# A change to a kernel

A Trainium2 kernel in raw Bass. Each change is traced through the code before it is run; then its result is given, and at the end why.

## The inputs

The reference program's inputs, by name, type and shape:

~~~text
L0_attn_x: float32 [8, 512, 128]
L0_attn_Wkqv: float32 [4, 128, 384]
L0_attn_Wm1: float32 [4, 128, 256]
L0_attn_bm1: float32 [4, 256]
L0_attn_Wm2: float32 [4, 128, 128]
L0_attn_bm2: float32 [4, 128]
L0_attn_gn_g: float32 [4, 128]
L0_attn_gn_b: float32 [4, 128]
L0_attn_Wf1: float32 [4, 128, 256]
L0_attn_bf1: float32 [4, 256]
L0_attn_Wf2: float32 [4, 256, 128]
L0_attn_bf2: float32 [4, 128]
L0_attn_ln_g: float32 [4, 128]
L0_attn_ln_b: float32 [4, 128]
L0_ffn_Wg: float32 [8, 128]
L0_ffn_We: float32 [8, 128, 128]
L0_ffn_be: float32 [8, 128]
~~~

## The kernel

This version passes the check below. Parts that the changes do not touch are left out, as marked.

~~~python
from contextlib import ExitStack
import concourse.bass as bass
from concourse import mybir
F32 = mybir.dt.float32
F32R = mybir.dt.float32r
ALU = mybir.AluOpType
ACT = mybir.ActivationFunctionType
AX = mybir.AxisListType
P = 128
EPS = 1e-5
AUG = P + 2
B1A, B1G, HALF_B1G, B2, GN_G, GN_B, BF1A, BF1B, BF2, LN_G, LN_B = range(11)
MIX, FEED, FINISH = slice(B1A, GN_G), slice(GN_G, LN_G), slice(LN_G, LN_B + 1)
def retention_moe(nc, x, Wkqv, Wm1, bm1, Wm2, bm2, gn_g, gn_b, Wf1, bf1, Wf2, bf2, ln_g, ln_b,
                  Wg, We, be, constants, out):
    NB, S, D = x.shape
    L = Wkqv.shape[0]
    E = Wg.shape[0]
    C = S // P
    ITEMS = NB * L
    CHUNKS = NB * C
    CE = C * E
    HALF = E // 2
    BATCH = NB // 2
    RC = BATCH * C
    assert D == P and C == 4 and ITEMS == CHUNKS and RC * E == P
    ctx = ExitStack()
    with ctx:
        def sb(name, *shape, dtype=F32):
            return ctx.enter_context(nc.sbuf_tensor(name, list(shape), dtype))
        def bank(name):
            return ctx.enter_context(nc.psum_tensor(name, [P, 512], F32))
        def sem(name):
            return ctx.enter_context(nc.semaphore(name))
        const = sb("const", P, 2 * P + C + E * E)
        ident, causal = const[:, 0:P], const[:, P:2 * P]
        row_norm = const[:, 2 * P:2 * P + C]
        norms = row_norm.rearrange("p (b c) -> p b c", b=2)
        earlier = const[:, 2 * P + C:]
# ... lines 40 to 43 left out
        wm2_raw = sb("wm2_raw", P, L, D)
        wf1_raw = sb("wf1_raw", P, L, 2 * D)
        wf2_raw = sb("wf2_raw", P, L, 2, D)
        kqv_t = sb("kqv_t", P, 2, 3 * D)
# ... lines 48 to 57 left out
        a_w = sb("a_w", P, D)
        b_w = sb("b_w", P, 2, 2 * D, dtype=F32R)
        w2_w = sb("w2_w", P, D)
        ln_w = sb("ln_w", P, 2, D)
        f1_w = sb("f1_w", P, 2, 2 * D, dtype=F32R)
        f2_w = sb("f2_w", P, 2, D)
        mix_p = sb("mix_p", P, 4)
        feed_p = sb("feed_p", P, 5)
        finish_p = sb("finish_p", P, 2)
# ... lines 67 to 73 left out
        den = sb("den", P, 3, 2, 2)
        o_tok = sb("o_tok", P, C, D)
        ot = sb("ot", P, 2, S, dtype=F32R)
        tanh_g = sb("tanh_g", P, S)
        a_in = sb("a_in", P, S)
        gated = sb("gated", P, S)
# ... lines 80 to 94 left out
        zt = sb("zt", P, S)
        z_tok = sb("z_tok", P, C, D)
        ln_stats = sb("ln_stats", P, C, 6)
        ln_mv = sb("ln_mv", P, C, 2)
        ln_var = sb("ln_var", P, C)
        ln_rstd = sb("ln_rstd", P, C)
# ... lines 101 to 122 left out
        sum_one = sb("sum_one", P, D)
        X1, X2, Y1, Y2, Z1, Z2 = (bank(b) for b in ("X1", "X2", "Y1", "Y2", "Z1", "Z2"))
        O = ctx.enter_context(nc.psum_tensor("O", [P, 2, 512], F32))
        X3, M1 = O[:, 0, :], O[:, 1, :]
        o_sums = O[:, :, 0:2 * AUG].rearrange("p b (c a) -> p b c a", c=2)
        def several(kind, names):
            return [kind(name) for name in names.split()]
        consts_in, kqv_in, wm1_in, w_in, rows_in, gate_in, experts_in, be_in, bc_in, ones_set = several(
            sem, "consts_in kqv_in wm1_in w_in rows_in gate_in experts_in be_in bc_in ones_set")
        turned, turned_set, folded, folded_set, params_t, params_set, gate_t, gate_set, expert_t, expert_rounded, expert_set = several(
            sem, "turned turned_set folded folded_set params_t params_set gate_t gate_set expert_t expert_rounded expert_set")
# ... lines 134 to 143 left out
        gt_set, past_one, past_two, past_set, scores_set = several(sem, "gt_set past_one past_two past_set scores_set")
        den_one, den_set, inv_set, o_set = several(sem, "den_one den_set inv_set o_set")
        ot_done, ot_set, gate_done, a_done, tanh_set, a_set, gated_set, mixed_set, mixed_done = several(
            sem, "ot_done ot_set gate_done a_done tanh_set a_set gated_set mixed_set mixed_done")
        gn_stats, gn_aggr, gn_means, gn_mean, gn_dev, gn_parts, gn_var, gn_veps, gn_rstd, gn_scale, gn_coef = several(
            sem, "gn_stats gn_aggr gn_means gn_mean gn_dev gn_parts gn_var gn_veps gn_rstd gn_scale gn_coef")
        gn_done, y_set, f1a_done, f1b_done, gelu_a, gelu_b, f2_done, z_set = several(
            sem, "gn_done y_set f1a_done f1b_done gelu_a gelu_b f2_done z_set")
        z_turned, ln_stats_set, ln_aggr, ln_veps, ln_rs, norm_set, h_turned, ht_set, scaled_set, ha_set = several(
            sem, "z_turned ln_stats_set ln_aggr ln_veps ln_rs norm_set h_turned ht_set scaled_set ha_set")
        a_loaded, mix_loaded, feed_loaded, finish_loaded = several(
            sem, "a_loaded mix_loaded feed_loaded finish_loaded")
        result_set = sem("result_set")
        z_tok_set, ln_off_set, weights_set, b_rounded, b_set, f1_rounded, f1_set, ot_parts, y_rounded, y_rest, chunk_rounded = several(
            sem, "z_tok_set ln_off_set weights_set b_rounded b_set f1_rounded f1_set ot_parts y_rounded y_rest chunk_rounded")
        class Item:
            def __init__(self, n, layer, count):
                self.n, self.k, self.layer, self.layers, self.count = n, n % NB, layer, layer + 1, count
            last = property(lambda self: self.count(self.n))
            now = property(lambda self: self.count(self.n + 1))
            next = property(lambda self: self.count(self.n + 1 + NB))
        def slots(eng, numbers, slot, turn=None):
            counts = {}
            def count(items):
                if items not in counts:
                    counts[items] = items if turn is None else eng.snap(NB * turn + items)
                return counts[items]
            def at(j):
                if turn is None and not 0 <= j < ITEMS:
                    return None
                return Item(j, j // NB if turn is None else turn + j // NB, count)
            for n in numbers:
                slot(n, at)
        def full_slots(eng, slot):
            with eng.Fori(0, L - 1) as turn:
                slots(eng, range(3, 3 + NB), slot, turn)
            slots(eng, range(ITEMS - NB + 3, ITEMS + 3), slot)
        def last_layer(item):
            return isinstance(item.layer, int) and item.layer == L - 1
        block = ctx.enter_context(nc.Block())
        @block.sync
        def _(sp):
# ... lines 186 to 200 left out
            sp.dma_start(wm2_raw[:, :, :], Wm2.rearrange("l p n -> p l n")).then_inc(w_in, 16)
            sp.dma_start(wf1_raw[:, :, :], Wf1.rearrange("l p n -> p l n")).then_inc(w_in, 16)
            sp.dma_start(wf2_raw[:, :, :, :], Wf2.rearrange("l (h p) n -> p l h n", h=2)).then_inc(w_in, 16)
            sp.wait_ge(ones_set, 1)
            for j in range(P // E):
                sp.dma_start(expert_b[E * j:E * j + E, j % C], be).then_inc(be_in, 16)
# ... lines 207 to 213 left out
        def _(pe):
            def product(dst, weights, moving):
                pe.matmul(dst, weights(0), moving(0), start=True, stop=False)
                pe.matmul(dst, weights(1), moving(0), start=False, stop=False)
                return pe.matmul(dst, weights(0), moving(1), start=False, stop=True)
            def turn_kqv(l):
                if l >= 2:
                    pe.wait_ge(turned_set, l - 1)
                for j in range(3):
                    mm = pe.transpose((X1, X2)[l % 2][:, j * D:(j + 1) * D], kqv_raw[:, l, j * D:(j + 1) * D], ident)
                mm.then_inc(turned, 1)
            def fold(l):
                pe.wait_ge(turned_set, l + 1)
                if l >= 2:
                    pe.wait_ge(folded_set, l - 1)
                bank, w = (X3, M1)[l % 2], kqv_t[:, l % 2]
                pe.matmul(bank[:, 0:D], w[:, D:2 * D], w[:, 0:D], start=True, stop=True)
                pe.matmul(bank[:, D:3 * D], w[:, 2 * D:], wm1_raw[:, l, :], start=True, stop=True).then_inc(folded, 1)
            def take_in(k):
                pe.wait_ge(ha_set, k + 1)
                if k >= 2:
                    pe.wait_ge(xnt_set, k - 1)
                for c in range(C):
                    mm = pe.transpose((Y1, Y2)[k % 2][:, c * P:(c + 1) * P], ha[:, k, c, 0:D], ident)
                mm.then_inc(h_turned, 1)
            def ask_gate(k):
                pe.wait_ge(xnt_set, k + 1)
                batch, j = divmod(k, BATCH)
                for c in range(C):
                    mm = pe.matmul((Z1, Z2)[batch][:, (j * C + c) * E:(j * C + c + 1) * E],
                                   xnt[:, k * C + c, :], gate_w[:, :], start=True, stop=True)
                if j == BATCH - 1:
                    mm.then_inc(logits_done, 1)
            def route_biases(batch, slot_before):
                pe.wait_ge(gt_set, slot_before + 1)
# ... lines 249 to 253 left out
                pe.transpose(X1[:, 0:P], route[:, batch * RC:(batch + 1) * RC, :].rearrange("p c e -> p (c e)"),
                             ident).then_inc(route_turned, 1)
                pe.wait_ge(route_t_set, batch + 1)
                if not batch:
# ... lines 258 to 271 left out
            pe.wait_ge(gate_in, 16)
            pe.transpose(Z2[:, 0:E], gate_rows[:, :], ident[0:E, 0:E]).then_inc(gate_t, 1)
            take_in(0)
            turn_kqv(2)
            fold(1)
            take_in(1)
            pe.wait_ge(gate_set, 1)
            ask_gate(0)
            turn_kqv(3)
            fold(2)
            take_in(2)
            ask_gate(1)
            fold(3)
            take_in(3)
            ask_gate(2)
            pe.wait_ge(rows_in, 16 * 10)
            pe.transpose(Z2[:, 0:10 * L], rows[:, :], ident[0:10 * L, 0:10 * L]).then_inc(params_t, 1)
            take_in(4)
            ask_gate(3)
            pe.wait_ge(params_set, 1)
            for k in range(5, NB):
                take_in(k)
                ask_gate(k - 1)
            pe.wait_ge(experts_in, 16)
            pe.wait_ge(folded_set, L)
            for e in range(E):
                mm = pe.transpose((X3, M1)[e // HALF][:, e % HALF * D:(e % HALF + 1) * D], expert_rows[:, e, :], ident)
            mm.then_inc(expert_t, 1)
            ask_gate(NB - 1)
            pe.wait_ge(expert_set, 1)
            def slot(n, at):
                mine, mixing, feeding, finishing = at(n), at(n - 1), at(n - 2), at(n - 3)
                if mine:
                    k = mine.k
                    if k == 0:
                        pe.wait_ge(a_loaded, mine.layers)
                    pe.wait_ge(ht_set, mine.now)
                    if finishing:
                        pe.wait_ge(prod_a, finishing.now)
                    pe.matmul(X1[:, :], a_w[:, :], ht[:, k, :], start=True, stop=True).then_inc(g_done, 1)
                if mine:
                    pe.wait_ge(ha_set, mine.now)
                    if finishing:
                        pe.wait_ge(prod_b, finishing.now)
                    for c in range(C - 1):
                        mm = pe.matmul(X2[:, c * AUG:c * AUG + D + 1], ha[:, k, c, 0:D], ha[:, k, c, 0:D + 1],
                                       start=True, stop=True)
                    mm.then_inc(gram_done, 1)
                if mixing:
                    pe.wait_ge(o_set, mixing.now)
                    for c in range(C):
                        mm = pe.transpose(Y2[:, c * P:(c + 1) * P], o_tok[:, c, :], ident)
                    mm.then_inc(ot_done, 1)
                if mine:
                    pe.wait_ge(gt_set, mine.now)
                    for c in range(C):
                        mm = pe.matmul(X3[:, c * P:(c + 1) * P], ht[:, k, c * P:(c + 1) * P], gt[:, c * P:(c + 1) * P],
                                       start=True, stop=True)
                    mm.then_inc(scores_done, 1)
                if feeding:
                    pe.wait_ge(chunk_set, feeding.now)
                    if not mine:
                        pe.wait_ge(prod_a, finishing.now)
                    product(X1[:, :], lambda part: chunk_t[:, feeding.k % 2, part, :],
                            lambda part: expert_w[:, part, 0:HALF * D]).then_inc(experts_a, 1)
                if mixing:
                    if mixing.k == 0:
                        pe.wait_ge(mix_loaded, mixing.layers)
                        pe.wait_ge(b_set, mixing.layers)
                    pe.wait_ge(ot_parts, mixing.now)
                    product(Y2[:, :], lambda part: b_w[:, part, D:], lambda part: ot[:, part, :]).then_inc(gate_done, 1)
                    if feeding:
                        pe.wait_ge(gn_done, feeding.now)
                    product(Y1[:, :], lambda part: b_w[:, part, 0:D], lambda part: ot[:, part, :]).then_inc(a_done, 1)
                if feeding:
                    if mine:
                        pe.wait_ge(past_set, mine.now)
                    else:
                        pe.wait_ge(prod_b, finishing.now)
                    product(X2[:, :], lambda part: chunk_t[:, feeding.k % 2, part, :],
                            lambda part: expert_w[:, part, HALF * D:]).then_inc(experts_b, 1)
                    if feeding.k == 0:
                        pe.wait_ge(feed_loaded, feeding.layers)
                        pe.wait_ge(f1_set, feeding.layers)
                    pe.wait_ge(y_rounded, feeding.now)
                    rounded, rest = y_parts[:, 0, :], y_parts[:, 1, :]
                    pe.matmul(Z2[:, :], f1_w[:, 0, D:], rounded, start=True, stop=False)
                    pe.matmul(Z2[:, :], f1_w[:, 1, D:], rounded, start=False, stop=False)
                    if finishing:
                        pe.wait_ge(z_tok_set, finishing.now)
                    pe.matmul(Z1[:, :], f1_w[:, 0, 0:D], rounded, start=True, stop=False)
                    pe.matmul(Z1[:, :], f1_w[:, 1, 0:D], rounded, start=False, stop=False)
                    pe.wait_ge(y_rest, feeding.now)
                    pe.matmul(Z2[:, :], f1_w[:, 0, D:], rest, start=False, stop=True).then_inc(f1b_done, 1)
                    pe.matmul(Z1[:, :], f1_w[:, 0, 0:D], rest, start=False, stop=True).then_inc(f1a_done, 1)
                if mixing:
                    pe.wait_ge(mixed_set, mixing.now)
                    pe.matmul(Y1[:, :], w2_w[:, :], mixed[:, :], start=True, stop=True).then_inc(mixed_done, 1)
                if feeding:
                    pe.wait_ge(gelu_b, feeding.now)
                    pe.matmul(Z2[:, :], f2_w[:, 1, :], gelu[:, 1, :], start=True, stop=False)
                    pe.wait_ge(gelu_a, feeding.now)
                    pe.matmul(Z2[:, :], f2_w[:, 0, :], gelu[:, 0, :], start=False, stop=True).then_inc(f2_done, 1)
                if finishing and not last_layer(finishing):
                    pe.wait_ge(norm_set, finishing.now)
                    for c in range(C):
                        mm = pe.transpose(Z1[:, c * P:(c + 1) * P], norm[:, c, :], ident)
                    mm.then_inc(h_turned, 1)
                if mixing:
                    pe.wait_ge(gn_means, mixing.now)
                    pe.matmul(Y2[:, 0:1], mean_of[:, :], gn_m[:, :], start=True, stop=True).then_inc(gn_mean, 1)
                if mine:
                    pe.wait_ge(past_set, mine.now)
                    pe.wait_ge(scores_set, mine.now)
                    for c in range(C):
                        dst = o_sums[:, c // 2, c % 2, 0:D + 1]
                        mm = pe.matmul(dst, scores[:, c * P:(c + 1) * P], ha[:, k, c, 0:D + 1],
                                       start=True, stop=(c == 0))
                        if c:
                            mm = pe.matmul(dst, gt[:, c * P:(c + 1) * P], past[:, c - 1, 0:D + 1],
                                           start=False, stop=True)
                    mm.then_inc(o_done, 1)
                if mixing:
                    pe.wait_ge(gn_parts, mixing.now)
                    pe.matmul(Y2[:, 0:1], mean_of[:, :], gn_p[:, :], start=True, stop=True).then_inc(gn_var, 1)
                if feeding:
                    if finishing and not last_layer(finishing):
                        pe.wait_ge(ht_set, finishing.next)
                    pe.wait_ge(z_set, feeding.now)
                    for c in range(C):
                        mm = pe.transpose(Z1[:, c * P:(c + 1) * P], zt[:, c * P:(c + 1) * P], ident)
                    mm.then_inc(z_turned, 1)
            slots(pe, [0, 1], slot)
            route_biases(0, 1)
# ... lines 406 to 409 left out
        def _(act):
            def set_kqv(l):
                act.wait_ge(turned, l + 1)
                if l >= 2:
                    act.wait_ge(folded, l - 1)
                act.copy(kqv_t[:, l % 2], (X1, X2)[l % 2][:, 0:3 * D]).then_inc(turned_set, 1)
            def set_folded(l):
                bank = (X3, M1)[l % 2]
                act.wait_ge(folded, l + 1)
                act.mul(a_all[:, l, :], bank[:, 0:D], float(D) ** -0.5)
                act.copy(b_all[:, l, :], bank[:, D:3 * D]).then_inc(folded_set, 1)
            def set_xnt(k):
                bank = (Y1, Y2)[k % 2]
                act.wait_ge(h_turned, k + 1)
                act.copy(ht[:, k, :], bank[:, :]).then_inc(ht_set, 1)
                act.copy(xnt[:, k * C:(k + 1) * C, :].rearrange("p c t -> p (c t)"), bank[:, :]).then_inc(xnt_set, 1)
            def exponents(batch):
                act.wait_ge(less_top, batch + 1)
                act.activation(expo[:, :, :], expo[:, :, :], ACT.Exp).then_inc(expo_set, 1)
            def turn_route(batch):
                act.wait_ge(route_turned, batch + 1)
                if batch:
                    act.wait_ge(bias_done, batch * BATCH)
                act.copy(route_t[:, :], X1[:, 0:P]).then_inc(route_t_set, 1)
            def load_a(item):
                act.wait_ge(g_done, item.last)
                act.copy(a_w[:, :], a_all[:, item.layer, :]).then_inc(a_loaded, 1)
            def load_mix(item):
                if item.n:
                    act.wait_ge(gn_parts, item.last)
                act.copy(b_w[:, 0, :], b_all[:, item.layer, :]).then_inc(b_rounded, 1)
                act.mul(w2_w[:, :], wm2_raw[:, item.layer, :], 0.5)
                act.copy(mix_p[:, :], params[:, MIX, item.layer]).then_inc(mix_loaded, 1)
            def load_feed(item):
                if item.n:
                    act.wait_ge(z_set, item.last)
                act.copy(f1_w[:, 0, :], wf1_raw[:, item.layer, :]).then_inc(f1_rounded, 1)
                act.copy(f2_w[:, :, :], wf2_raw[:, item.layer, :, :])
                act.copy(feed_p[:, :], params[:, FEED, item.layer]).then_inc(feed_loaded, 1)
            def slot(n, at):
                mine, mixing, feeding, finishing = at(n), at(n - 1), at(n - 2), at(n - 3)
                if finishing:
                    act.wait_ge(z_turned, finishing.now)
                    if finishing.n:
                        act.wait_ge(norm_set, finishing.last)
                    act.copy(z_tok[:, :, :].rearrange("p c d -> p (c d)"), Z1[:, :]).then_inc(z_tok_set, 1)
                if mine:
                    act.wait_ge(g_done, mine.now)
                    act.copy(gt[:, :], X1[:, :]).then_inc(gt_set, 1)
                following = at(n + 1)
                if following and following.k == 0:
                    load_a(following)
                if mixing:
                    act.wait_ge(ot_done, mixing.now)
                    act.copy(ot[:, 0, :], Y2[:, :]).then_inc(ot_set, 1)
                if feeding:
                    act.wait_ge(gn_coef, feeding.now)
                    act.activation(gn_out[:, :], Y1[:, :], ACT.Identity, bias=gn_c[:, 0:1],
                                   scale=gn_s[:, 0:1]).then_inc(gn_done, 1)
                if mixing:
                    if mixing.k == 0:
                        act.wait_ge(mix_loaded, mixing.layers)
                    act.wait_ge(gate_done, mixing.now)
                    act.activation(tanh_g[:, :], Y2[:, :], ACT.Tanh, bias=mix_p[:, 2:3], scale=0.5).then_inc(tanh_set, 1)
                if feeding:
                    act.wait_ge(y_set, feeding.now)
                    if finishing:
                        act.wait_ge(f1a_done, finishing.now)
                    act.copy(y_parts[:, 0, :], y[:, feeding.k % 2, :]).then_inc(y_rounded, 1)
                if mixing:
                    act.wait_ge(a_done, mixing.now)
                    act.activation(a_in[:, :], Y1[:, :], ACT.Identity, bias=mix_p[:, 0:1]).then_inc(a_set, 1)
                if feeding:
                    act.wait_ge(f1b_done, feeding.now)
                    act.activation(gelu[:, 1, :], Z2[:, :], ACT.Gelu, bias=feed_p[:, 3:4]).then_inc(gelu_b, 1)
                    act.wait_ge(f1a_done, feeding.now)
                    act.activation(gelu[:, 0, :], Z1[:, :], ACT.Gelu, bias=feed_p[:, 2:3]).then_inc(gelu_a, 1)
                if finishing:
                    act.wait_ge(ln_off_set, finishing.now)
                    if finishing.n:
                        act.wait_ge(scaled_set, finishing.last)
                    for c in range(C):
                        last = act.activation(norm[:, c, :], z_tok[:, c, :], ACT.Identity, bias=ln_off[:, c:c + 1],
                                              scale=ln_rstd[:, c:c + 1])
                    last.then_inc(norm_set, 1)
                if mixing:
                    if n == 1:
                        act.wait_ge(route_set, 1)
                    if finishing:
                        act.wait_ge(experts_b, finishing.now)
                        act.wait_ge(prod_b, finishing.now)
                    act.copy(chunk_t[:, mixing.k % 2, 0, :], xnt[:, mixing.last, :]).then_inc(chunk_rounded, 1)
                    act.copy(chunk_r[:, mixing.k % 2, :], route[:, mixing.last, :]).then_inc(weights_set, 1)
                if finishing and not last_layer(finishing):
                    k = finishing.k
                    if k == 0:
                        act.wait_ge(finish_loaded, finishing.layers)
                    act.wait_ge(h_turned, finishing.next)
                    act.activation(ht[:, k, :], Z1[:, :], ACT.Identity, bias=finish_p[:, 1:2],
                                   scale=finish_p[:, 0:1]).then_inc(ht_set, 1)
                if mine and mine.k == 0:
                    load_mix(mine)
                if mixing and mixing.k == 0:
                    load_feed(mixing)
                if feeding and feeding.k == 0:
                    if feeding.n:
                        act.wait_ge(ha_set, feeding.count(feeding.n + NB))
                        act.wait_ge(ht_set, feeding.count(feeding.n + NB))
                    act.copy(ln_w[:, :, :], ln_bc[:, :, feeding.layer, :])
                    act.copy(finish_p[:, :], params[:, FINISH, feeding.layer]).then_inc(finish_loaded, 1)
            set_kqv(0)
            set_kqv(1)
# ... lines 522 to 543 left out
            for h, half in enumerate((X3, M1)):
                last = act.copy(expert_w[:, 0, h * HALF * D:(h + 1) * HALF * D], half[:, :])
            last.then_inc(expert_rounded, 1)
            act.wait_ge(folded_set, L)
            act.wait_ge(params_set, 1)
# ... lines 549 to 560 left out
        def _(dve):
            dve.memset(ha[:, :, :, D:], 1.0)
            dve.memset(mean_of[:, :], 1.0 / P)
            dve.memset(minus_half[:, :], -0.5)
            dve.memset(expert_b[:, :, :], 0.0).then_inc(ones_set, 1)
            def read_in(k):
                dve.wait_ge(x_loaded[k], 16)
                for c in range(C):
                    last = dve.bn_stats(in_st[:, k, c, :], x_in[:, k, c, :])
                last.then_inc(in_stats, 1)
                dve.wait_ge(in_stats, k + 1)
                for c in range(C):
                    last = dve.bn_aggr(in_mv[:, k, c, :], in_st[:, k, c, :])
                last.then_inc(in_aggr, 1)
                dve.wait_ge(in_aggr, k + 1)
                dve.tensor_scalar(in_v[:, k, :], in_mv[:, k, :, 1], EPS, None, ALU.add).then_inc(in_var, 1)
            def normalise_in(k):
                dve.wait_ge(in_rstd, k + 1)
                for c in range(C):
                    last = dve.tensor_scalar(ha[:, k, c, 0:D], x_in[:, k, c, :], in_mv[:, k, c, 0:1],
                                             in_r[:, k, c:c + 1], ALU.subtract, ALU.mult)
                last.then_inc(ha_set, 1)
            def route_batch(batch):
                one = (P, RC, E)
# ... lines 585 to 597 left out
                dve.tensor_tensor(expo[:, :, :], logits[:, :, :], top[:, :].unsqueeze(2).to_broadcast(one),
                                  ALU.subtract).then_inc(less_top, 1)
                dve.tensor_tensor(beats[:, :, :, :], theirs, own, ALU.is_gt).then_inc(beats_set, 1)
                dve.wait_ge(ties_set, nth)
# ... lines 602 to 621 left out
            def add_biases(batch):
                for j in range(BATCH):
                    k = batch * BATCH + j
                    dve.wait_ge(bias_done, k + 1)
                    flat = x_in[:, k].rearrange("p c d -> p (c d)")
                    dve.tensor_tensor(flat, (X1, X2)[j % 2][:, :], flat, ALU.add).then_inc(bias_set, 1)
            def weigh(which, bank, done, chunk):
                dve.wait_ge(done, chunk.now)
                experts = slice(which * HALF, (which + 1) * HALF)
                weights = chunk_r[:, chunk.k % 2, experts].unsqueeze(2).to_broadcast((P, HALF, D))
                dve.tensor_tensor(prod[:, experts, :], bank.rearrange("p (e d) -> p e d", e=HALF), weights,
                                  ALU.mult).then_inc((prod_a, prod_b)[which], 1)
            def slot(n, at):
                mine, mixing, feeding, finishing = at(n), at(n - 1), at(n - 2), at(n - 3)
                if mixing:
                    dve.wait_ge(o_done, mixing.now)
                    dve.tensor_tensor(den[:, 0], o_sums[:, :, :, D], norms, ALU.max).then_inc(den_one, 1)
                if feeding:
                    dve.wait_ge(gn_var, feeding.now)
                    dve.tensor_scalar(gn_v[:, :], Y2[:, 0:1], EPS, None, ALU.add).then_inc(gn_veps, 1)
                if mixing:
                    dve.wait_ge(den_one, mixing.now)
                    dve.scalar_tensor_tensor(den[:, 1], o_sums[:, :, :, D], -1.0, den[:, 0],
                                             ALU.mult, ALU.max).then_inc(den_set, 1)
                    dve.wait_ge(den_set, mixing.now)
                    dve.reciprocal(den[:, 2], den[:, 1]).then_inc(inv_set, 1)
                    dve.wait_ge(inv_set, mixing.now)
                    dve.tensor_tensor(o_tok[:, :, :].rearrange("p (b c) d -> p b c d", b=2), o_sums[:, :, :, 0:D],
                                      den[:, 2].unsqueeze(3).to_broadcast((P, 2, 2, D)), ALU.mult).then_inc(o_set, 1)
                if feeding:
                    if feeding.k == 0:
                        dve.wait_ge(feed_loaded, feeding.layers)
                    dve.wait_ge(gn_rstd, feeding.now)
                    dve.tensor_tensor(gn_s[:, :], gn_r[:, :], feed_p[:, 0:1], ALU.mult).then_inc(gn_scale, 1)
                    dve.wait_ge(gn_scale, feeding.now)
                    dve.scalar_tensor_tensor(gn_c[:, :], gn_b2[:, :], gn_s[:, 0:1], feed_p[:, 1:2],
                                             ALU.mult, ALU.add).then_inc(gn_coef, 1)
                if mixing:
                    dve.wait_ge(ot_set, mixing.now)
                    dve.tensor_tensor(ot[:, 1, :], Y2[:, :], ot[:, 0, :].bitcast(F32), ALU.subtract).then_inc(ot_parts, 1)
                    if mixing.k == 0:
                        dve.wait_ge(b_rounded, mixing.layers)
                        dve.tensor_tensor(b_w[:, 1, :], b_all[:, mixing.layer, :], b_w[:, 0, :].bitcast(F32),
                                          ALU.subtract).then_inc(b_set, 1)
                if feeding:
                    k = feeding.k
                    dve.wait_ge(gn_done, feeding.now)
                    dve.tensor_tensor(y[:, k % 2, :], gn_out[:, :], ht[:, k, :], ALU.add).then_inc(y_set, 1)
                if feeding and feeding.k == 0:
                    dve.wait_ge(f1_rounded, feeding.layers)
                    dve.tensor_tensor(f1_w[:, 1, :], wf1_raw[:, feeding.layer, :], f1_w[:, 0, :].bitcast(F32),
                                      ALU.subtract).then_inc(f1_set, 1)
                if mine:
                    dve.wait_ge(gram_done, mine.now)
                    dve.tensor_copy(past[:, 0, 0:D + 1], X2[:, 0:D + 1]).then_inc(past_one, 1)
                    dve.wait_ge(past_one, mine.now)
                    dve.tensor_tensor(past[:, 1, 0:D + 1], past[:, 0, 0:D + 1], X2[:, AUG:AUG + D + 1],
                                      ALU.add).then_inc(past_two, 1)
                    dve.wait_ge(past_two, mine.now)
                    dve.tensor_tensor(past[:, 2, 0:D + 1], past[:, 1, 0:D + 1], X2[:, 2 * AUG:2 * AUG + D + 1],
                                      ALU.add).then_inc(past_set, 1)
                if finishing:
                    dve.wait_ge(z_tok_set, finishing.now)
                    for c in range(C):
                        last = dve.bn_stats(ln_stats[:, c, :], z_tok[:, c, :])
                    last.then_inc(ln_stats_set, 1)
                if mine:
                    dve.wait_ge(scores_done, mine.now)
                    dve.tensor_tensor(scores[:, :].rearrange("p (c i) -> p c i", c=C),
                                      X3.rearrange("p (c i) -> p c i", c=C),
                                      causal.unsqueeze(1).to_broadcast((P, C, P)), ALU.mult).then_inc(scores_set, 1)
                if finishing:
                    dve.wait_ge(ones_set, 1)
                    dve.wait_ge(ln_stats_set, finishing.now)
                    for c in range(C):
                        last = dve.bn_aggr(ln_mv[:, c, :], ln_stats[:, c, :])
                    last.then_inc(ln_aggr, 1)
                if mixing:
                    if mixing.k == 0:
                        dve.wait_ge(mix_loaded, mixing.layers)
                    dve.wait_ge(a_set, mixing.now)
                    dve.scalar_tensor_tensor(gated[:, :], Y2[:, :], mix_p[:, 1:2], a_in[:, :],
                                             ALU.add, ALU.mult).then_inc(gated_set, 1)
                if finishing:
                    dve.wait_ge(ln_aggr, finishing.now)
                    dve.tensor_scalar(ln_var[:, :], ln_mv[:, :, 1], EPS, None, ALU.add).then_inc(ln_veps, 1)
                if mixing:
                    dve.wait_ge(gated_set, mixing.now)
                    dve.scalar_tensor_tensor(mixed[:, :], tanh_g[:, :], 1.0, gated[:, :],
                                             ALU.add, ALU.mult).then_inc(mixed_set, 1)
                if finishing:
                    dve.wait_ge(ln_rs, finishing.now)
                    dve.scalar_tensor_tensor(ln_off[:, :], ln_mv[:, :, 0], -1.0, ln_rstd[:, :],
                                             ALU.mult, ALU.mult).then_inc(ln_off_set, 1)
                if mixing:
                    dve.wait_ge(mixed_done, mixing.now)
                    dve.bn_stats(gn_st[:, :], Y1[:, :]).then_inc(gn_stats, 1)
                if feeding:
                    if finishing:
                        dve.wait_ge(four_set, finishing.now)
                    dve.wait_ge(weights_set, feeding.now)
                    weigh(0, X1, experts_a, feeding)
                if mixing:
                    dve.wait_ge(ones_set, 1)
                    dve.wait_ge(gn_stats, mixing.now)
                    dve.bn_aggr(gn_mv[:, :], gn_st[:, :]).then_inc(gn_aggr, 1)
                    dve.wait_ge(gn_aggr, mixing.now)
                    dve.tensor_tensor(gn_m[:, :], gn_mv[:, 0:1], mix_p[:, 3:4], ALU.add).then_inc(gn_means, 1)
                if feeding:
                    weigh(1, X2, experts_b, feeding)
                if finishing:
                    x_chunk = x_in[:, :, :, :].rearrange("p k c d -> p (k c) d")[:, finishing.last, :]
                    dve.wait_ge(one_set, finishing.now)
                    dve.tensor_tensor(x_chunk, x_chunk, sum_one[:, :], ALU.add).then_inc(x_added, 1)
                if feeding:
                    dve.wait_ge(f2_done, feeding.now)
                    dve.scalar_tensor_tensor(zt[:, :], Z2[:, :], feed_p[:, 4:5], y[:, feeding.k % 2, :],
                                             ALU.add, ALU.add).then_inc(z_set, 1)
                if mixing:
                    dve.wait_ge(gn_mean, mixing.now)
                    dve.wait_ge(gn_means, mixing.now)
                    dve.tensor_scalar(gn_d[:, :], Y2[:, 0:1], -1.0, gn_m[:, 0:1], ALU.mult, ALU.add).then_inc(gn_dev, 1)
                    dve.tensor_scalar(gn_b2[:, :], Y2[:, 0:1], -1.0, mix_p[:, 3:4], ALU.mult, ALU.add)
                    dve.wait_ge(gn_dev, mixing.now)
                    dve.scalar_tensor_tensor(gn_p[:, :], gn_d[:, :], gn_d[:, 0:1], gn_mv[:, 1:2],
                                             ALU.mult, ALU.add).then_inc(gn_parts, 1)
                    dve.wait_ge(chunk_rounded, mixing.now)
                    parts = chunk_t[:, mixing.k % 2]
                    dve.tensor_tensor(parts[:, 1, :], xnt[:, mixing.last, :], parts[:, 0, :].bitcast(F32),
                                      ALU.subtract).then_inc(chunk_set, 1)
                if finishing and last_layer(finishing):
                    k = finishing.k
                    dve.wait_ge(ha_set, finishing.next)
# ... lines 755 to 762 left out
            for h, half in enumerate((X3, M1)):
                cols = slice(h * HALF * D, (h + 1) * HALF * D)
                last = dve.tensor_tensor(expert_w[:, 1, cols], half[:, :], expert_w[:, 0, cols].bitcast(F32), ALU.subtract)
            last.then_inc(expert_set, 1)
            slots(dve, [0], slot)
            route_batch(0)
# ... lines 769 to 776 left out
        def _(pool):
            def slot(n, at):
# ... lines 779 to 788 left out
                if finishing:
                    pool.wait_ge(two_set, finishing.now)
                    if finishing.n:
                        pool.wait_ge(x_added, finishing.last)
                    pool.tensor_tensor(sum_one[:, :], sum_two[:, 0, :], sum_two[:, 1, :], ALU.add).then_inc(one_set, 1)
                if feeding:
                    pool.wait_ge(y_rounded, feeding.now)
                    pool.tensor_tensor(y_parts[:, 1, :], y[:, feeding.k % 2, :], y_parts[:, 0, :].bitcast(F32),
                                       ALU.subtract).then_inc(y_rest, 1)
                if finishing:
                    k = finishing.k
                    pool.wait_ge(ln_veps, finishing.now)
                    pool.tensor_tensor(ln_rstd[:, :], ln_var[:, :], minus_half[:, :], ALU.pow).then_inc(ln_rs, 1)
                    if k == 0:
                        pool.wait_ge(finish_loaded, finishing.layers)
                    pool.wait_ge(norm_set, finishing.now)
                    weights = [ln_w[:, j, :].unsqueeze(1).to_broadcast((P, C, D)) for j in range(2)]
                    pool.tensor_tensor(scaled[:, :, :], norm[:, :, :], weights[0], ALU.mult).then_inc(scaled_set, 1)
                    pool.wait_ge(scaled_set, finishing.now)
                    pool.tensor_tensor(ha[:, k, :, 0:D], scaled[:, :, :], weights[1], ALU.add).then_inc(ha_set, 1)
            pool.wait_ge(ones_set, 1)
            for k in range(NB):
                pool.wait_ge(in_var, k + 1)
# ... lines 812 to 814 left out
_INS = ['x', 'Wkqv', 'Wm1', 'bm1', 'Wm2', 'bm2', 'gn_g', 'gn_b', 'Wf1', 'bf1', 'Wf2', 'bf2', 'ln_g', 'ln_b']
_NAMES = [f"L0_attn_{name}" for name in _INS] + ['L0_ffn_Wg', 'L0_ffn_We', 'L0_ffn_be']
def _constants(tokens, experts):
    import numpy as np
    rank = np.arange(P)
    norm = 1 + np.sqrt(np.arange(tokens, dtype=np.float32))
    earlier = np.tril(np.ones((experts, experts)), -1).reshape(1, -1)
    return np.concatenate([np.eye(P), rank[:, None] <= rank[None, :], norm.reshape(-1, P).T,
                           np.repeat(earlier, P, 0)], 1).astype(np.float32)
def kernel(**inputs):
# ... lines 825 to 831 left out
    for name in _NAMES:
        a = _np.ascontiguousarray(inputs[name])
        arrays[f"in_{name}_dram"] = a
        args.append(nc.dram_tensor(f"in_{name}_dram", a.shape, _mybir.dt.from_np(a.dtype), kind="ExternalInput").ap())
    consts = _constants(x.shape[1], gate.shape[0])
    arrays["constants_dram"] = consts
    args.append(nc.dram_tensor("constants_dram", consts.shape, F32, kind="ExternalInput").ap())
    args.append(nc.dram_tensor("out_0_dram", x.shape, F32, kind="ExternalOutput").ap())
# ... lines 840 to 843 left out
~~~

## The check

Each version is built for the chip and then run in the instruction-level simulator with its race detector on. The run must end, and the outputs must be finite and agree with the reference within bounds. A version can fail by a data race, a semaphore race, a deadlock, NaN or inf, wrong values, a read of memory that it has not written, or a refusal by the build. The simulator fills memory that was never written with NaN and refuses most reads of bytes that still belong to an earlier tile.

## Change 1, to the kernel above

~~~diff
--- before.py
+++ after.py
@@ -309,6 +309,11 @@
                     if finishing:
                         pe.wait_ge(prod_a, finishing.now)
                     pe.matmul(X1[:, :], a_w[:, :], ht[:, k, :], start=True, stop=True).then_inc(g_done, 1)
+                if mixing:
+                    pe.wait_ge(o_set, mixing.now)
+                    for c in range(C):
+                        mm = pe.transpose(Y2[:, c * P:(c + 1) * P], o_tok[:, c, :], ident)
+                    mm.then_inc(ot_done, 1)
                 if mine:
                     pe.wait_ge(ha_set, mine.now)
                     if finishing:
@@ -317,12 +322,6 @@
                         mm = pe.matmul(X2[:, c * AUG:c * AUG + D + 1], ha[:, k, c, 0:D], ha[:, k, c, 0:D + 1],
                                        start=True, stop=True)
                     mm.then_inc(gram_done, 1)
-                if mixing:
-                    pe.wait_ge(o_set, mixing.now)
-                    for c in range(C):
-                        mm = pe.transpose(Y2[:, c * P:(c + 1) * P], o_tok[:, c, :], ident)
-                    mm.then_inc(ot_done, 1)
-                if mine:
                     pe.wait_ge(gt_set, mine.now)
                     for c in range(C):
                         mm = pe.matmul(X3[:, c * P:(c + 1) * P], ht[:, k, c * P:(c + 1) * P], gt[:, c * P:(c + 1) * P],
@@ -339,10 +338,10 @@
                         pe.wait_ge(mix_loaded, mixing.layers)
                         pe.wait_ge(b_set, mixing.layers)
                     pe.wait_ge(ot_parts, mixing.now)
-                    product(Y2[:, :], lambda part: b_w[:, part, D:], lambda part: ot[:, part, :]).then_inc(gate_done, 1)
                     if feeding:
                         pe.wait_ge(gn_done, feeding.now)
                     product(Y1[:, :], lambda part: b_w[:, part, 0:D], lambda part: ot[:, part, :]).then_inc(a_done, 1)
+                    product(Y2[:, :], lambda part: b_w[:, part, D:], lambda part: ot[:, part, :]).then_inc(gate_done, 1)
                 if feeding:
                     if mine:
                         pe.wait_ge(past_set, mine.now)
@@ -466,19 +465,18 @@
                     act.wait_ge(gn_coef, feeding.now)
                     act.activation(gn_out[:, :], Y1[:, :], ACT.Identity, bias=gn_c[:, 0:1],
                                    scale=gn_s[:, 0:1]).then_inc(gn_done, 1)
-                if mixing:
-                    if mixing.k == 0:
-                        act.wait_ge(mix_loaded, mixing.layers)
-                    act.wait_ge(gate_done, mixing.now)
-                    act.activation(tanh_g[:, :], Y2[:, :], ACT.Tanh, bias=mix_p[:, 2:3], scale=0.5).then_inc(tanh_set, 1)
                 if feeding:
                     act.wait_ge(y_set, feeding.now)
                     if finishing:
                         act.wait_ge(f1a_done, finishing.now)
                     act.copy(y_parts[:, 0, :], y[:, feeding.k % 2, :]).then_inc(y_rounded, 1)
                 if mixing:
+                    if mixing.k == 0:
+                        act.wait_ge(mix_loaded, mixing.layers)
                     act.wait_ge(a_done, mixing.now)
                     act.activation(a_in[:, :], Y1[:, :], ACT.Identity, bias=mix_p[:, 0:1]).then_inc(a_set, 1)
+                    act.wait_ge(gate_done, mixing.now)
+                    act.activation(tanh_g[:, :], Y2[:, :], ACT.Tanh, bias=mix_p[:, 2:3], scale=0.5).then_inc(tanh_set, 1)
                 if feeding:
                     act.wait_ge(f1b_done, feeding.now)
                     act.activation(gelu[:, 1, :], Z2[:, :], ACT.Gelu, bias=feed_p[:, 3:4]).then_inc(gelu_b, 1)
@@ -656,6 +654,11 @@
                     dve.wait_ge(gn_scale, feeding.now)
                     dve.scalar_tensor_tensor(gn_c[:, :], gn_b2[:, :], gn_s[:, 0:1], feed_p[:, 1:2],
                                              ALU.mult, ALU.add).then_inc(gn_coef, 1)
+                if finishing:
+                    dve.wait_ge(z_tok_set, finishing.now)
+                    for c in range(C):
+                        last = dve.bn_stats(ln_stats[:, c, :], z_tok[:, c, :])
+                    last.then_inc(ln_stats_set, 1)
                 if mixing:
                     dve.wait_ge(ot_set, mixing.now)
                     dve.tensor_tensor(ot[:, 1, :], Y2[:, :], ot[:, 0, :].bitcast(F32), ALU.subtract).then_inc(ot_parts, 1)
@@ -667,10 +670,6 @@
                     k = feeding.k
                     dve.wait_ge(gn_done, feeding.now)
                     dve.tensor_tensor(y[:, k % 2, :], gn_out[:, :], ht[:, k, :], ALU.add).then_inc(y_set, 1)
-                if feeding and feeding.k == 0:
-                    dve.wait_ge(f1_rounded, feeding.layers)
-                    dve.tensor_tensor(f1_w[:, 1, :], wf1_raw[:, feeding.layer, :], f1_w[:, 0, :].bitcast(F32),
-                                      ALU.subtract).then_inc(f1_set, 1)
                 if mine:
                     dve.wait_ge(gram_done, mine.now)
                     dve.tensor_copy(past[:, 0, 0:D + 1], X2[:, 0:D + 1]).then_inc(past_one, 1)
@@ -681,25 +680,25 @@
                     dve.tensor_tensor(past[:, 2, 0:D + 1], past[:, 1, 0:D + 1], X2[:, 2 * AUG:2 * AUG + D + 1],
                                       ALU.add).then_inc(past_set, 1)
                 if finishing:
-                    dve.wait_ge(z_tok_set, finishing.now)
+                    dve.wait_ge(ones_set, 1)
+                    dve.wait_ge(ln_stats_set, finishing.now)
                     for c in range(C):
-                        last = dve.bn_stats(ln_stats[:, c, :], z_tok[:, c, :])
-                    last.then_inc(ln_stats_set, 1)
+                        last = dve.bn_aggr(ln_mv[:, c, :], ln_stats[:, c, :])
+                    last.then_inc(ln_aggr, 1)
+                if feeding and feeding.k == 0:
+                    dve.wait_ge(f1_rounded, feeding.layers)
+                    dve.tensor_tensor(f1_w[:, 1, :], wf1_raw[:, feeding.layer, :], f1_w[:, 0, :].bitcast(F32),
+                                      ALU.subtract).then_inc(f1_set, 1)
                 if mine:
                     dve.wait_ge(scores_done, mine.now)
                     dve.tensor_tensor(scores[:, :].rearrange("p (c i) -> p c i", c=C),
                                       X3.rearrange("p (c i) -> p c i", c=C),
                                       causal.unsqueeze(1).to_broadcast((P, C, P)), ALU.mult).then_inc(scores_set, 1)
-                if finishing:
-                    dve.wait_ge(ones_set, 1)
-                    dve.wait_ge(ln_stats_set, finishing.now)
-                    for c in range(C):
-                        last = dve.bn_aggr(ln_mv[:, c, :], ln_stats[:, c, :])
-                    last.then_inc(ln_aggr, 1)
                 if mixing:
                     if mixing.k == 0:
                         dve.wait_ge(mix_loaded, mixing.layers)
                     dve.wait_ge(a_set, mixing.now)
+                    dve.wait_ge(tanh_set, mixing.now)
                     dve.scalar_tensor_tensor(gated[:, :], Y2[:, :], mix_p[:, 1:2], a_in[:, :],
                                              ALU.add, ALU.mult).then_inc(gated_set, 1)
                 if finishing:
~~~

### Trace

1. The diff, hunk by hunk.
 - PE: the four `o_tok` transposes into Y2 (`ot_done`) move ahead of the gram matmuls (X2); gram and scores (X3) join in one `if mine`.
 - PE: the Y1 product (`a_done`) now precedes the Y2 product (`gate_done`).
 - ACT: tanh (reads Y2, writes `tanh_g`) moves after `y_rounded` and `a_in`; the `mix_loaded` wait moves ahead of `a_in`.
 - DVE: `bn_stats` on `z_tok` moves before `ot_parts`; `bn_aggr` before scores; the `f1_w[:, 1]` subtraction after `past`/`bn_aggr`.
 - DVE: `gated` gains `dve.wait_ge(tanh_set, mixing.now)`.

2. Could the early transposes overwrite live Y2? They keep `pe.wait_ge(o_set, mixing.now)`. In DVE order, the previous slot's `gn_d` and `gn_b2` reads and this slot's `gn_v` read of `Y2[:, 0:1]` all precede the `o_tok` write, whose increment comes after a chain of waits on `den_one`, `den_set` and `inv_set`. The Trainium skill's VectorE page describes a queue in which an unheld op may start early, but strict FIFO service; three completion waits lie after the `gn_v` read. Y2 is free.

3. Did X3 lose a guard? Scores write bank X3, half of O, which DVE reads up to `o_set`. The `o_set` wait is still ahead of scores on PE, only further ahead. Gram keeps `ha_set` and `prod_b`. The name `k` is set in the first `if mine`, so the merged block has it.

4. Can gram behind `o_set` close a cycle? At n=0 no mixing exists. At n=1, PE waits `o_set>=1`; DVE reaches it from `o_done>=1`, which PE posted at the end of slot 0. The DVE lines before `o_set` need `o_done`, and from n=2 also `gn_var>=n-1`, posted in the previous PE slot. None needs `gram_done`, whose only printed reader is `past`, later in the slot. `route_batch` is partly unseen, yet PE already waited on `o_set` in slot 1 before `route_biases`. At n=ITEMS, `mine` is None and gram vanishes. No cycle.

5. Y1 before Y2: what guards each? Y1 is last read by `gn_out`; `gn_done` stands before it. At n=1 there is no feeding, but `ask_gate(NB - 1)` made PE wait for `xnt_set>=NB`, so the copies out of Y1 are finished. Y2's readers are the `ot[:, 0]` copy and `ot[:, 1]` subtraction; `ot_parts` follows both. The weights wait `b_set` precedes both products.

6. ACT order: y_rounded needs `y_set`, which needs `gn_done`, earlier on ACT; `f1a_done` for finishing is a previous slot's. Then `a_done` needs `ot_parts` and `gn_done`; `gate_done` follows on PE with no new wait. ACT stalls on nothing later than itself. `a_in` reads `mix_p`, and `mix_loaded` now precedes it. Overwriting `a_in` and `tanh_g`: `a_done` follows this slot's `ot_parts`, after DVE waited last slot's `gated_set`; PE also waited last slot's `mixed_set`. Both old readers are done.

7. Does `a_set` still imply what it did? Formerly it came after tanh, so it covered `gate_done`, the `tanh_g` bytes and ACT's Y2 read. Now it covers none of them. Left alone, `gated` could read Y2 during the product or beside ACT, and the PSUM page calls even two reads in one bank and quadrant a collision. The added `tanh_set>=mixing.now` waits for tanh's completion, hence `gate_done`; item 0 gives 1, item 1 gives 2, one increment each. `mixed` reads `tanh_g` behind the same wait.

8. DVE `bn_stats` early: at n=3, `z_tok_set>=1` comes from ACT's first line in slot 3, fed by `z_turned>=1` from PE slot 2. ACT's slot-2 tail (`load_mix`, `load_feed`, `ln_w`) waits only on slot-2 events: `gn_parts`, `z_set`, and counts for items already finished. In a middle trip the tail's `ha_set`/`ht_set` come from finishing work in that same slot. No DVE line of the next slot is needed, so no loop.

9. `ln_stats` and `ln_mv` reuse: ACT's `z_tok` copy comes after ACT's wait for `ln_off_set` of the previous item, whose operation is the last reader of `ln_mv`. `ln_aggr`, waited last slot, ends the old `ln_stats` read. `bn_aggr` keeps its `ln_stats_set` wait.

10. `f1_set` later: DVE first needs `gram_done`, issued by PE before its `f1_set` wait, and PE's `past_set` wait already required those operations. `f1_rounded` followed `z_set` of the old item, so old weights are idle.

11. No ordering is found open. The riskiest new access is `gated` reading Y2 with ACT's tanh now after `a_in`; `dve.wait_ge(tanh_set, mixing.now)` closes it. Forecast: the version passes.

Verdict before the run: it passes the check (chance of passing: 93 in 100).

### Result

The version passed the check.

## Why change 1 passed

A near version failed with a data race:

~~~text
PsumBankConflict: PSUM bank conflict (core 0): DVE READ(Y2) and the earlier Activation READ(Y2) both use PSUM bank 3, partitions 0-31, and nothing orders them: the earlier instruction is Activation instruction #44 and engine DVE is only synchronized with Activation instructions through #43.
Prior Instruction I-1523 : ACT Activation wait:S[gate_done]>=1 out=[dt.float32@tanh_g_set:[[512, 128], [1, 512]]] in=[dt.float32@Y2_set:[[512, 128], [1, 512]], dt.float32@mix_p_set+2:[[4, 128], [1, 1]], 0.5, 0] func=ActivationFunctionType.Tanh  update:S[tanh_set]++1
[cut]
~~~

From that version to this one:

~~~diff
--- before.py
+++ after.py
@@ -699,5 +699,5 @@
                         dve.wait_ge(mix_loaded, mixing.layers)
                     dve.wait_ge(a_set, mixing.now)
-                    dve.wait_ge(gate_done, mixing.now)
+                    dve.wait_ge(tanh_set, mixing.now)
                     dve.scalar_tensor_tensor(gated[:, :], Y2[:, :], mix_p[:, 1:2], a_in[:, :],
                                              ALU.add, ALU.mult).then_inc(gated_set, 1)
@@ -706,5 +706,4 @@
                     dve.tensor_scalar(ln_var[:, :], ln_mv[:, :, 1], EPS, None, ALU.add).then_inc(ln_veps, 1)
                 if mixing:
-                    dve.wait_ge(tanh_set, mixing.now)
                     dve.wait_ge(gated_set, mixing.now)
                     dve.scalar_tensor_tensor(mixed[:, :], tanh_g[:, :], 1.0, gated[:, :],
~~~

The easiest place to break is `gated`, which reads Y2 on DVE. Before the change ACT ran tanh ahead of `a_in`, so `a_set` followed tanh's read of Y2 and its write of `tanh_g`. The change puts tanh after `a_in`, so `a_set` no longer covers it. The added `dve.wait_ge(tanh_set, mixing.now)` ahead of `gated` restores the order. It also covers `gate_done`, which tanh itself awaits, and the `tanh_g` read in `mixed`.

The near version put `dve.wait_ge(gate_done, mixing.now)` there and held `tanh_set` until before `mixed`. `gate_done` shows that PE has finished writing Y2, not that ACT has finished reading it. The message names exactly that pair: a DVE READ(Y2) and Activation #44, I-1523, the tanh waiting on `gate_done>=1`, in bank 3, partitions 0-31. DVE was synchronized only through #43, likely the `a_in` activation behind `a_set`.

The deciding rule is on the PSUM skill page, and the message agrees: two engines may not touch one bank and quadrant at once, two reads included.

On a chip. No chip run of this version is shown, and a pass in the simulator leaves that open.

The trace in hindsight. The forecast was right. Step 7 decided it: it saw that `a_set` stopped covering tanh, that two reads collide, and that `tanh_set` closes both.

Step 8 is false in one place: "ACT's slot-2 tail (`load_mix`, `load_feed`, `ln_w`)". At n=2 `mine.k` is 2 and `mixing.k` is 1, so neither load runs; only the `ln_w` block does, and with `feeding.n` 0 it waits on nothing. Its conclusion stands.

Step 2 credits strict FIFO service to the VectorE page, which does not state it; the PSUM page does. Its conclusion, that Y2 is free, stands.

Step 4 leaned on `route_batch`, partly left out. The pass settles, for the simulator, the doubts over a cycle through `o_set` and the earlier `bn_stats`.

To carry over. When two operations on one engine swap places, list what the later one's semaphore used to imply for other engines. A wait for the PSUM writer does not order two readers on different engines, which collide in one bank and quadrant.
